# A change to a kernel

A Trainium2 kernel in raw Bass. Each change is traced through the code before it is run; then its result is given, and at the end why.

## The inputs

The reference program's inputs, by name, type and shape:

~~~text
x: float32 [32, 128, 1024]
ctx_4096: float32 [32, 128, 1024]
L0_xattn_Wq: float32 [64, 128]
L0_xattn_bq: float32 [64]
L0_xattn_Wk: float32 [64, 128]
L0_xattn_bk: float32 [64]
L0_xattn_Wv: float32 [128, 128]
L0_xattn_bv: float32 [128]
L0_ffn_weight: float32 [1024, 1024]
L0_ffn_bias: float32 [1024]
L0_ffn_gate_w: float32 [8, 1024]
L0_ffn_in_channel_scale: float32 [8, 1024]
L0_ffn_out_channel_scale: float32 [8, 1024]
L1_xattn_Wq: float32 [1024, 1024]
L1_xattn_bq: float32 [1024]
L1_xattn_Wk: float32 [1024, 1024]
L1_xattn_bk: float32 [1024]
L1_ffn_A: float32 [8, 16, 1024]
L1_ffn_B: float32 [8, 1024, 16]
L1_ffn_Wr: float32 [8, 1024]
L1_ffn_br: float32 [8]
~~~

## The kernel

This version passes the check below. Parts that the changes do not touch are left out, as marked.

~~~python
from contextlib import ExitStack
import concourse.bass as bass
from concourse import mybir
F32 = mybir.dt.float32
F32R = mybir.dt.float32r
ALU = mybir.AluOpType
ACT = mybir.ActivationFunctionType
AX_X = mybir.AxisListType.X
P = 128
HALF = 512
EPS = 1e-5
class Steps:
    def __init__(self, sem, per):
        self.sem, self.per = sem, per
# ... lines 15 to 22 left out
def build(nc, x, ctx_, wq0, bq0, wk0, bk0, wv0, bv0, w_ffn, b_ffn, gate, ics, ocs,
          wq1, bq1, wk1, bk1, a1, b1, wr1, br1, out):
    NB, S, D = x.shape
    DQK = wq0.shape[0]
# ... lines 27 to 29 left out
    T = D // P
    SCALE1 = float(D) ** -0.5
    LORA = 2.0 * E
    TS = T // 2
    assert S == P and HR == P and 2 * DQK == P and D == 2 * HALF
    top = ExitStack()
    with top:
        def sb(name, shape, dt=F32, stack=top):
            return stack.enter_context(nc.sbuf_tensor(name, shape, dt))
        def sem(name, stack=top):
            return stack.enter_context(nc.semaphore(name))
# ... lines 41 to 43 left out
        wqkT = sb("wqkT", [P, P])
# ... lines 45 to 58 left out
        with ExitStack() as before:
            ics_f = sb("ics_f", [96, D], F32, before)
            ocs_f = sb("ocs_f", [96, D], F32, before)
        ics3 = sb("ics3", [96, D], F32R)
        ocs3 = sb("ocs3", [96, D], F32R)
# ... lines 64 to 77 stand in the diff
        lowT = sb("lowT", [P, T, HR + E])
# ... lines 79 to 81 left out
        with ExitStack() as shared_memory:
            c_in = sb("c_in", [P, D], F32, shared_memory)
            xn = sb("xn", [P, D], F32, shared_memory)
        y_hi = sb("y_hi", [P, T, P], F32R)
        y_lo = sb("y_lo", [P, T, P], F32R)
        c_loaded = sem("c_loaded")
        xn_loaded = sem("xn_loaded")
        with ExitStack() as tmp:
# ... lines 90 to 98 left out
            STAGES = 4
            m_stage = sb("m_stage", [P, STAGES, HALF], F32R, tmp)
            bias_cols = sb("bias_cols", [P, 2 * T], F32, tmp)
            scale_hi = bias_rows[64:96, :]
            bank = [tmp.enter_context(nc.psum_tensor(f"setup{i}", [P, HALF], F32)) for i in range(8)]
# ... lines 104 to 124 left out
            m_hi_made = sem("m_hi_made", tmp)
# ... lines 126 to 130 left out
            m_stored = [sem(f"m_stored{i}", tmp) for i in range(STAGES)]
            f_order = list(range(TS, T)) + list(range(TS))
# ... lines 133 to 141 left out
            def columns(i):
                return slice((i % 2) * HALF, (i % 2 + 1) * HALF)
            def key_columns(ft):
                return slice((ft % TS) * P, (ft % TS + 1) * P)
            with nc.Block() as block:
                @block.sync
                def _(sp):
# ... lines 149 to 153 left out
                    for i in range(2):
                        sp.dma_start(wk_nat_late[:, i * TS:(i + 1) * TS, :],
                                     wk1[i * HALF:(i + 1) * HALF, 0:HALF].rearrange("(t p) f -> p t f", p=P)).then_inc(wk_late_in[i], 16)
# ... lines 157 to 168 left out
                    sp.dma_start(c_in[:, :], ctx_[0]).then_inc(c_loaded, 16)
                    sp.dma_start(xn[:, :], x[0]).then_inc(xn_loaded, 16)
                    for dst, src in ((bqk_col[0:DQK, :], bq0.unsqueeze(1)), (bqk_col[DQK:P, :], bk0.unsqueeze(1)),
                                     (bv_col[:, :], bv0.unsqueeze(1)), (br_rows[:, :], br1.partition_broadcast(P))):
# ... lines 173 to 181 stand in the diff
                        if (kind, i) == ("b", 1):
                            sp.wait_ge(scales_split, 6)
                            sp.dma_start(bias_rows[:, :], b_ffn.partition_broadcast(P)).then_inc(bias_rows_in, 16)
                        if (kind, i) == ("sign", T - 1):
# ... lines 186 to 192 stand in the diff
                def _(pool):
# ... lines 194 to 206 left out
                def _(act):
                    for t in range(T):
                        act.wait_ge(rows_in[t], 2 * 16)
                        nc.scalar.activation(wq_hi[:, t, :], wq_nat[:, t, :], ACT.Identity).then_inc(wq_hi_made, 1)
# ... lines 211 to 228 left out
                def _(dve):
# ... lines 230 to 272 left out
                    for n, (kind, i) in enumerate(groups):
# ... lines 274 to 288 left out
                        elif kind == "b":
                            turned = s[:, :].rearrange("q (t p) -> q t p", t=4)
                            hi, lo = (b[:, :].rearrange("q (p t) -> q t p", t=T)[:, 4 * i:4 * i + 4, :] for b in (bT_hi, bT_lo))
                            nc.vector.tensor_copy(hi, turned).then_inc(b_hi_made, 1)
                            dve.wait_ge(b_hi_made, i + 1)
                            last = nc.vector.tensor_tensor(lo, turned, hi.bitcast(F32), ALU.subtract)
                        elif kind == "bk_col":
                            nc.vector.tensor_copy(key_bias[:, :], s[:, 0:T])
                            last = nc.vector.tensor_copy(bqbk[:, :], s[:, T:T + 1])
# ... lines 298 to 304 stand in the diff
                            last = nc.vector.tensor_copy(query_bias[:, columns(i)], s[:, :])
                        last.then_inc(copied, 1)
                @block.tensor
                def _(pe):
                    mm = nc.tensor.matmul
# ... lines 310 to 402 left out
        q_hl = sb("q_hl", [P, D], F32R)
# ... lines 404 to 419 stand in the diff
        res = sb("res", [P, D])
        xnT = sb("xnT", [P, T, P])
        den_wide = xnT[:, 0:2, :].rearrange("p t c -> p (t c)")
# ... lines 423 to 450 left out
        def psum(name, shape):
            return top.enter_context(nc.psum_tensor(name, shape, F32))
        scores = [psum(f"scores{i}", [P, D]) for i in range(2)]
        acc = psum("acc", [P, D])
        shared = [psum(f"shared{i}", [P, HALF]) for i in range(2)]
# ... lines 456 to 461 left out
        normed = [sem(f"normed{i}") for i in range(4)]
        cT_done = sem("cT_done")
        qk_done = sem("qk_done")
# ... lines 465 to 467 left out
        kw_unit_done = sem("kw_unit_done")
        m_loaded = [sem(f"m_loaded{i}") for i in range(SLOTS)]
# ... lines 470 to 472 left out
        den_done = sem("den_done")
# ... lines 474 to 480 stand in the diff
        route_done = sem("route_done")
# ... lines 482 to 485 left out
        sc1_done = sem("sc1_done")
# ... lines 487 to 491 left out
        cT_hi_ready = sem("cT_hi_ready")
        cT_lo_ready = sem("cT_lo_ready")
# ... lines 494 to 500 left out
        kw_ready = sem("kw_ready")
# ... lines 502 to 505 left out
        p_summed = sem("p_summed")
# ... lines 507 to 513 stand in the diff
        biased = sem("biased")
# ... lines 515 to 540 left out
        TURN_NORM, TURN_EVICT, TURN_SOFT = 40, 4, 8
# ... lines 542 to 547 stand in the diff
            if isinstance(b, int):
# ... lines 549 to 566 stand in the diff
                        sp.dma_start(c_val[:, :], ctx_[c]).then_inc(val_loaded, 16)
# ... lines 568 to 587 stand in the diff
                        sp.dma_start(q_m[DQK:P, :].bitcast(F32), q_hl[0:DQK, :].bitcast(F32)).then_inc(doubled, 16)
                        sp.wait_ge(k_hi_ready, nth(2, b, 2))
                        sp.dma_start(k_hh[0:DQK, :].bitcast(F32), k_hh[DQK:P, :].bitcast(F32)).then_inc(doubled, 16)
# ... lines 591 to 597 stand in the diff
                iterations(sp, body)
                sp.wait_ge(stored, 16 * NB)
            @block.gpsimd
            def _(pool):
# ... lines 602 to 607 left out
                def norm_scale(i, b):
                    pool.wait_ge(var_ready[i], nth(1, b, 1))
                    pool.wait_ge(normed[i], nth(2, b - 1, 2) if i == 3 else nth(1, b - 1, 1))
                    pool_norm[i].begin(b)
# ... lines 612 to 618 stand in the diff
                        pool.wait_ge(out_ready, nth(2, c - 1, 2))
                        nc.gpsimd.tensor_tensor(res[:, :], x1[:, :], bias_rows[:, :], ALU.add).then_inc(biased, 1)
                    if chain:
                        norm_scale(2, c)
                    if prepare:
                        norm_scale(0, b)
                    if prepare and not attend:
                        constants()
                    if chain:
                        norm_scale(3, c)
                    if attend:
                        norm_scale(1, a)
                iterations(pool, body)
            @block.scalar
            def _(act):
                def normalize(i, b, to, src, columns=slice(0, D)):
                    act.wait_ge(shift_ready[i], nth(1, b, 1))
                    nc.scalar.activation(to[:, columns], src[:, columns], ACT.Identity, bias=shift[i][:, :],
                                         scale=rstd[i][:, :]).then_inc(normed[i], 1)
                def normalize_half(i, b, h, to, src):
                    act.wait_ge(shift_ready[i], nth(1, b, 1))
                    nc.scalar.activation(to[:, half(h)], src[:, half(h)], ACT.Identity, bias=shift[i][:, :],
                                         scale=rstd[i][:, :]).then_inc(normed[i], 1)
                def first_rows(c, banks):
                    act.wait_ge(xnT_done[1], nth(2, c, 1))
                    nc.scalar.activation(tile4(xnT, 0), banks[0], ACT.Identity).then_inc(xnT_a_ready[1], 1)
                    act.wait_ge(xnT_done[1], nth(2, c, 2))
                    nc.scalar.activation(tile4(xnT, 1), banks[1], ACT.Identity).then_inc(xnT_b_ready[1], 1)
                def evict_den(a, h):
                    act.wait_ge(den_turned, nth(2, a, h + 1))
                    act.wait_ge(x1_ready, nth(2, a - 1, 2))
                    nc.scalar.activation(den_rows[:, half(h)], scores[1][:, half(h)], ACT.Identity).then_inc(den_rows_ready, 1)
# ... lines 651 to 657 stand in the diff
                        normalize(1, c, xn_1, x1)
                        act.wait_ge(low_done, nth(1, c - 1, 1))
                        first_rows(c, (shared[0][:, :], shared[1][:, :]))
                    if chain:
                        act.wait_ge(gate_done, nth(1, c, 1))
                        nc.scalar.activation(gate_parts[:, :], shared[0][:, 0:P], ACT.Identity).then_inc(gate_parts_ready, 1)
                        act.wait_ge(r_max_ready, nth(1, c, 1))
                        nc.scalar.activation(r_exp[0][:, :], shared[0][:, P:P + E], ACT.Exp, bias=r_max[0][:, :],
                                             accum_out=r_sum[0][:, :]).then_inc(r_exp_ready, 1)
                        act.wait_ge(routeT_done, nth(1, c, 1))
# ... lines 668 to 676 stand in the diff
                            act.wait_ge(ffn_done, nth(2, c - 1, 2))
                            nc.scalar.activation(tile4(y_hi, h), tile4(xnT, h), ACT.Identity).then_inc(y_hi_ready, 1)
                    if chain:
                        for h in range(2):
                            act.wait_ge(oscale_done, nth(2, c, h + 1))
# ... lines 682 to 689 stand in the diff
                        if attend:
# ... lines 691 to 693 left out
                            nc.scalar.activation(prob[s % 2][:, :], scores[s % 2][:, :], ACT.Exp).then_inc(exp_ready, 1)
# ... lines 695 to 700 stand in the diff
                            nc.scalar.activation(p_hi[s % 2][:, :], prob[s % 2][:, :], ACT.Identity).then_inc(p_hi_ready, 1)
                        if chain and s == 3:
                            act.wait_ge(x2_ready, nth(2, c, 2))
                            normalize(2, c, xn_2, res, slice(0, D) if attend else half(0))
                        if chain and s == 6:
                            act_chain.begin(c)
                            act.wait_ge(s_max_ready, nth(1, c, 1))
                            act_chain.chain(act, nc.scalar.activation(r_bias[:, :], r_max[1][:, :], ACT.Identity, scale=SCALE1))
                            act_chain.end()
# ... lines 710 to 721 stand in the diff
                            nc.scalar.activation(q_hl[0:DQK, half(h)], scores[0][0:DQK, half(h)], ACT.Identity,
                                                 bias=bqk_col[0:DQK, :]).then_inc(q_hi_ready, 1)
                            nc.scalar.activation(k_hh[DQK:P, half(h)], scores[0][DQK:P, half(h)], ACT.Identity,
# ... lines 725 to 736 stand in the diff
# ... lines 737 to 744 left out
                    if chain:
                        act.wait_ge(sc1_done, nth(1, c, 1))
                        transposed_half(3, c)
                    if attend and not prepare:
                        act.wait_ge(xnT_done[3], nth(2, c, 2))
                        nc.scalar.activation(tile4(xnT, 1), shared[1][:, :], ACT.Identity).then_inc(xnT_b_ready[3], 1)
# ... lines 751 to 770 left out
            def _(dve):
# ... lines 772 to 809 left out
                def x1_half(a, h):
                    dve.wait_ge(den_rows_ready, nth(2, a, h + 1))
                    dve_attend.chain(dve, nc.vector.tensor_tensor(den_rows[:, half(h)], acc[:, half(h)], den_rows[:, half(h)], ALU.mult))
                    nc.vector.scalar_tensor_tensor(x1[:, half(h)], den_rows[:, half(h)], bv_col[:, :], x1[:, half(h)],
                                                   ALU.add, ALU.add).then_inc(x1_ready, 1)
                def y_remainder(c, h):
                    dve.wait_ge(y_hi_ready, nth(2, c, h + 1))
                    dve.wait_ge(ffn_done, nth(2, c - 1, 2))
                    nc.vector.tensor_tensor(tile4(y_lo, h), tile4(xnT, h), tile4(y_hi, h).bitcast(F32),
                                            ALU.subtract).then_inc(y_lo_ready, 1)
                def results(c, products):
                    dve.wait_ge(stored, nth(16, c - 1, 16))
                    dve.wait_ge(lora_scale_ready, nth(1, c, 1))
                    for h in range(2):
# ... lines 824 to 841 stand in the diff
# ... lines 842 to 896 left out
                    for s in range(T):
# ... lines 898 to 924 left out
                        if prepare and s == 3:
                            dve.wait_ge(xn_loaded, nth(16, b, 16))
                            dve_prepare.begin(b)
                            statistics(dve_prepare, 0, b, xn)
                            dve_prepare.end()
                        if chain and s == 4:
# ... lines 931 to 938 stand in the diff
                    if chain:
                        for h in (1, 0):
                            dve.wait_ge(att_done, nth(2, c, 2 - h))
                            nc.vector.scalar_tensor_tensor(res[:, half(h)], shared[h][:, :], r_inv[1][:, :], res[:, half(h)],
                                                           ALU.mult, ALU.add).then_inc(x3_ready, 1)
# ... lines 944 to 952 left out
                    if prepare:
                        for h in range(2):
# ... lines 955 to 957 left out
                            nc.vector.scalar_tensor_tensor(q_hl[DQK:P, half(h)], scores[0][0:DQK, half(h)], bqk_col[0:DQK, :],
                                                           q_hl[0:DQK, half(h)].bitcast(F32), ALU.add,
# ... lines 960 to 970 stand in the diff
# ... lines 971 to 1018 left out
            def _(pe):
                mm = nc.tensor.matmul
# ... lines 1021 to 1023 left out
                def transposes(h, src, semaphore, bank=None):
                    bank = shared[h][:, :] if bank is None else bank
                    for j in range(4):
                        t = 4 * h + j
                        last = nc.tensor.transpose(bank[:, j * P:(j + 1) * P], src[:, t * P:(t + 1) * P], ident[:, :])
                    last.then_inc(semaphore, 1)
# ... lines 1030 to 1034 left out
                def query_scores(a, t):
# ... lines 1036 to 1042 left out
                        pe.wait_ge(row_max, nth(8, a, t - 1))
# ... lines 1044 to 1061 stand in the diff
                def feed_forward(h, fs):
                    for f in fs:
                        mm(shared[h][:, :], y_hi[:, f, :], signT[:, f, half(h)], start=f == 0, stop=False)
                        last = mm(shared[h][:, :], y_lo[:, f, :], signT[:, f, half(h)], start=False, stop=f == T - 1)
# ... lines 1066 to 1094 left out
                def out_products(c, banks):
                    pe.wait_ge(lowT_hi_ready, nth(1, c, 1))
                    mm(banks[0], lowT_hi[:, :], bT_hi[:, half(0)], start=True, stop=False)
                    mm(banks[0], lowT_hi[:, :], bT_lo[:, half(0)], start=False, stop=False)
                    pe.wait_ge(lowT_lo_ready, nth(1, c, 1))
                    mm(banks[0], lowT_lo[:, :], bT_hi[:, half(0)], start=False, stop=True).then_inc(out_done, 1)
# ... lines 1101 to 1108 stand in the diff
                            query_scores(a, t)
                        if chain and attend and t == 1:
                            pe.wait_ge(normed[1], nth(1, c, 1))
                            for h in range(2):
# ... lines 1113 to 1119 stand in the diff
                                if r == 1:
# ... lines 1121 to 1143 left out
                            keep_busy(TURN_SOFT)
# ... lines 1145 to 1156 stand in the diff
                        pe.wait_ge(row_max, nth(8, a, 8))
                        nc.tensor.transpose(scores[0][0:T, 0:P], neg_max[:, :], ident[:, :]).then_inc(max_turned, 1)
# ... lines 1159 to 1178 left out
                    for s in range(T):
                        if attend and s + 2 < T:
                            key_scores(a, s + 2)
                        if chain and s == 3:
                            pe.wait_ge(normed[2], nth(1, c, 1))
# ... lines 1184 to 1187 left out
                        if chain and s == 4:
# ... lines 1189 to 1223 stand in the diff
                            for p, first in ((p_sum, True), (prob[1], False)):
                                for g in range(4):
# ... lines 1226 to 1235 stand in the diff
                        if attend:
# ... lines 1237 to 1249 left out
                    if chain:
                        for h in range(2):
                            if last_chain and h == 1:
# ... lines 1253 to 1259 stand in the diff
                        values(0, a)
# ... lines 1261 to 1263 left out
                    if chain:
                        pe.wait_ge(xnT_a_ready[3], nth(1, c, 1))
                        for f in range(T):
                            if f == TS:
                                pe.wait_ge(xnT_b_ready[3], nth(1, c, 1))
# ... lines 1269 to 1275 stand in the diff
                        keep_busy(TURN_SOFT)
                        pe.wait_ge(den_rows_ready, nth(2, a, 2))
                        pe.wait_ge(normed[1], nth(1, a, 1))
                        transposes(0, xn_1, xnT_done[1], scores[1][:, half(0)])
                        pe.wait_ge(other_half, 1)
                        transposes(1, xn_1, xnT_done[1], scores[1][:, half(1)])
                    if chain:
# ... lines 1283 to 1289 stand in the diff
_INS = ['x', 'ctx_4096', 'L0_xattn_Wq', 'L0_xattn_bq', 'L0_xattn_Wk', 'L0_xattn_bk', 'L0_xattn_Wv', 'L0_xattn_bv',
# ... lines 1291 to 1306 left out
~~~

## The check

Each version is built for the chip and then run in the instruction-level simulator with its race detector on. The run must end, and the outputs must be finite and agree with the reference within bounds. A version can fail by a data race, a semaphore race, a deadlock, NaN or inf, wrong values, a read of memory that it has not written, or a refusal by the build. The simulator fills memory that was never written with NaN and refuses most reads of bytes that still belong to an earlier tile. The race detector takes semaphore waits and drains, with what follows from them, as order. Queue order serves between TensorE's matmuls and transposes, except in the row-tile case below; on another engine it does not order a compute instruction's write after an earlier compute instruction's read, whatever the distance. It also counts as data races, when nothing orders them, two engines on one PSUM bank and 32-partition quadrant, reads included; two matmuls from different row tiles of one tiling mode into one bank and quadrant; and two Pool instructions in which different Q7 cores both read or both write the same 16 partitions, the cores being counted from each operand's start partition. A wait on an engine's compute instruction covers its earlier compute instructions. Most reads of SBUF or PSUM bytes last written under another tensor's name are refused, padding included.

## Change 1, to the kernel above

~~~diff
--- before.py
+++ after.py
@@ -64,14 +64,21 @@
         bias_rows = sb("bias_rows", [P, D])
         with ExitStack() as before:
             wk_hi = sb("wk_hi", [P, T, T, P], F32R, before)
-        m_hi = sb("m_hi", [P, T, D], F32R)
-        with ExitStack() as before:
-            wk_nat_late = sb("wk_nat_late", [P, T, HALF], F32, before)
-        with ExitStack() as before:
-            wk_lo_late = sb("wk_lo_late", [P, T, HALF], F32R, before)
+        with ExitStack() as whole:
+            m_hi = sb("m_hi", [P, T, D], F32R, whole)
+            with ExitStack() as before:
+                wk_nat_late = sb("wk_nat_late", [P, T, HALF], F32, before)
+            with ExitStack() as before:
+                wk_lo_late = sb("wk_lo_late", [P, T, HALF], F32R, before)
         SLOTS = 8
-        m_ring = sb("m_ring", [P, SLOTS, HALF], F32R)
-        m_low = nc.dram_tensor("m_low", [2 * T, P, HALF], F32, kind="Internal").ap()
+        UNITS = 16
+        m_ring = sb("m_ring", [P, SLOTS, 2, 2, P], F32R)
+        cT_hi = sb("cT_hi", [P, T, 2, P], F32R)
+        cT_lo = sb("cT_lo", [P, T, 2, P], F32R)
+        kwT = sb("kwT", [P, T, 2, P])
+        kw_first = sb("kw_first", [P, TS, 2, P])
+        c_odd = sb("c_odd", [P, D])
+        m_units = nc.dram_tensor("m_units", [2, TS, TS, P, 2, 2, P], F32, kind="Internal").ap()
         key_bias = sb("key_bias", [P, T])
         query_bias = sb("query_bias", [P, D])
         bqbk = sb("bqbk", [P, 1])
@@ -173,9 +180,15 @@
                         sp.dma_start(dst, src).then_inc(small_in, 16)
                     for n, (kind, i) in enumerate(groups):
                         if kind == "m":
+                            g = f_order[i // 2]
+                            sp.wait_ge(m_hi_made, i + 1)
+                            sp.dma_start(m_units[i % 2, :, g // 2, :, 0, g % 2, :].rearrange("f p c -> p f c"),
+                                         m_hi[:, g, columns(i)].rearrange("p (f c) -> p f c", f=TS).bitcast(F32)
+                                         ).then_inc(m_stored[i % STAGES], 16)
                             sp.wait_ge(copied, evicted_by_dve(n + 1))
-                            sp.dma_start(m_low[(i % 2) * T + f_order[i // 2]],
-                                         m_stage[:, i % STAGES, :].bitcast(F32)).then_inc(m_stored[i % STAGES], 16)
+                            sp.dma_start(m_units[i % 2, :, g // 2, :, 1, g % 2, :].rearrange("f p c -> p f c"),
+                                         m_stage[:, i % STAGES, :].rearrange("p (f c) -> p f c", f=TS).bitcast(F32)
+                                         ).then_inc(m_stored[i % STAGES], 16)
                         if (kind, i) == ("m", T - 1):
                             sp.wait_ge(filled, T)
                             sp.dma_start(wf_nat[:, :, :], w_ffn[0:HALF, :].rearrange("(t p) h -> p t h", p=P)).then_inc(wf_in, 16)
@@ -186,7 +199,7 @@
                             sp.wait_ge(filled, n + 1)
                             sp.dma_start(wf_nat[:, :, :], w_ffn[HALF:D, :].rearrange("(t p) h -> p t h", p=P)).then_inc(wf_in, 16)
                     for s in range(STAGES):
-                        sp.wait_ge(m_stored[s], 16 * 2 * T // STAGES)
+                        sp.wait_ge(m_stored[s], 32 * 2 * T // STAGES)
                     sp.wait_ge(bias_rows_in, 16)
                     sp.wait_ge(small_in, 9 * 16)
                 @block.gpsimd
@@ -298,7 +311,7 @@
                         elif kind == "m":
                             dve.wait_ge(m_hi_made, i + 1)
                             if i >= STAGES:
-                                dve.wait_ge(m_stored[i % STAGES], 16 * (i // STAGES))
+                                dve.wait_ge(m_stored[i % STAGES], 32 * (i // STAGES))
                             last = nc.vector.tensor_tensor(m_stage[:, i % STAGES, :], s[:, :],
                                                            m_hi[:, f_order[i // 2], columns(i)].bitcast(F32), ALU.subtract)
                         else:
@@ -404,16 +417,12 @@
         q_m = sb("q_m", [P, D], F32R)
         k_hh = sb("k_hh", [P, D], F32R)
         k_l1 = sb("k_l1", [P, D], F32R)
-        cT_hi = sb("cT_hi", [P, T, P], F32R)
-        cT_lo = sb("cT_lo", [P, T, P], F32R)
         neg_max = sb("neg_max", [P, T])
         prob = [sb(f"prob{i}", [P, D]) for i in range(2)]
         p_hi = [sb(f"p_hi{i}", [P, D], F32R) for i in range(2)]
         p_lo = [sb(f"p_lo{i}", [P, D], F32R) for i in range(2)]
         p_sum = sb("p_sum", [P, D])
         x1 = sb("x1", [P, D])
-        kw = x1
-        kwT = sb("kwT", [P, T, P])
         den_inv = sb("den_inv", [P, T])
         den_rows = prob[0]
         unread = prob[1]
@@ -474,7 +483,8 @@
         den_wide_ready = sem("den_wide_ready")
         den_cols_done = sem("den_cols_done")
         den_turned = sem("den_turned")
-        kwT_done = sem("kwT_done")
+        kw_moved = sem("kw_moved")
+        c_odd_loaded = sem("c_odd_loaded")
         xnT_done = [None] + [sem(f"xnT_done{i}") for i in (1, 2, 3)]
         gate_done = sem("gate_done")
         gate_parts_ready = sem("gate_parts_ready")
@@ -507,7 +517,6 @@
         den_inv_ready = sem("den_inv_ready")
         den_rows_ready = sem("den_rows_ready")
         x1_ready = sem("x1_ready")
-        kwT_ready = sem("kwT_ready")
         key_col_ready = sem("key_col_ready")
         xnT_a_ready = [None] + [sem(f"xnT_a_ready{i}") for i in (1, 2, 3)]
         xnT_b_ready = [None] + [sem(f"xnT_b_ready{i}") for i in (1, 2, 3)]
@@ -542,6 +551,12 @@
         KW_UNITS = (4, 5, 6, 7, 10, 11, 13, 14, 16)
         def half(h):
             return slice(h * HALF, (h + 1) * HALF)
+        def of_pair(buf, j, h):
+            return buf[:, 4 * h:4 * h + 4, j, :]
+        def bank4(bank):
+            return bank[:, :].rearrange("p (t c) -> p t c", t=4)
+        def turned_contexts(k, n):
+            return 2 * k + n
         def tile4(buf, h):
             return buf[:, 4 * h:4 * h + 4, :].rearrange("p t c -> p (t c)")
         def nth(per, b, n):
@@ -549,18 +564,21 @@
                 return max(0, per * min(b, NB - 1) + n)
             return b * per + n
         def iterations(engine, body):
-            for k in range(3):
-                body(k, True, k >= 1, k >= 2)
-            with engine.Fori(3, NB) as k:
-                body(k, True, True, True)
-            body(NB, False, True, True)
-            body(NB + 1, False, False, True)
+            for k in range(4):
+                body(k, k % 2, True, k >= 1, k >= 2)
+            with engine.Fori(4, NB - 1, 2) as k:
+                body(k, 0, True, True, True)
+                body(k + 1, 1, True, True, True)
+            body(NB, 0, False, True, True)
+            body(NB + 1, 1, False, False, True)
         with nc.Block() as block:
             @block.sync
             def _(sp):
-                def low_unit(u):
-                    sp.dma_start(m_ring[:, u % SLOTS, :].bitcast(F32), m_low[u]).then_inc(m_loaded[u % SLOTS], 16)
-                def body(k, prepare, attend, chain):
+                def key_unit(part, u):
+                    sp.dma_start(m_ring[:, u % SLOTS, :, :, :].rearrange("p e g c -> p (e g c)").bitcast(F32),
+                                 m_units[part, u // TS, u % TS].rearrange("p e g c -> p (e g c)")
+                                 ).then_inc(m_loaded[u % SLOTS], 16)
+                def body(k, odd, prepare, attend, chain):
                     b, a, c = k, k - 1, k - 2
                     if chain:
                         sp.wait_ge(att_done, nth(2, c - 1, 2))
@@ -568,20 +586,29 @@
                     if attend:
                         for u in range(12, 16):
                             sp.wait_ge(kw_unit_done, nth(16, a, u - SLOTS + 1))
-                            low_unit(u)
+                            key_unit(1 - odd, u)
+                    if prepare and not odd:
+                        sp.wait_ge(qk_done, nth(2, b - 1, 2))
+                        sp.dma_start(c_odd[:, :], ctx_[b + 1]).then_inc(c_odd_loaded, 16)
                     if prepare:
                         for u in range(SLOTS):
                             if attend:
                                 sp.wait_ge(kw_unit_done, nth(16, a, u + SLOTS + 1))
-                            low_unit(u)
+                            key_unit(odd, u)
                     if prepare and attend:
                         sp.wait_ge(ffn_done, nth(2, c, 2))
-                        sp.wait_ge(cT_done, nth(2, b - 1, 2))
-                        sp.dma_start(c_in[:, :], ctx_[b]).then_inc(c_loaded, 16)
+                        if not odd:
+                            sp.dma_start(c_in[:, :], ctx_[b]).then_inc(c_loaded, 16)
                         sp.wait_ge(v_done, nth(2, b - 1, 2))
                         sp.dma_start(xn[:, :], x[b]).then_inc(xn_loaded, 16)
-                    if attend:
-                        sp.wait_ge(kwT_done, nth(2, a, 2))
+                    if attend and odd:
+                        sp.wait_ge(kw_ready, nth(2, a, 2))
+                        sp.wait_ge(sc1_done, nth(1, c, 1))
+                        sp.dma_start(kwT[:, 0:TS, :, :].rearrange("p f j s -> p (f j s)"),
+                                     kw_first[:, :, :, :].rearrange("p f j s -> p (f j s)")).then_inc(kw_moved, 16)
+                    if attend:
+                        sp.wait_ge(biased, nth(1, c, 1))
+                        sp.wait_ge(normed[1], nth(1, c, 1))
                         sp.dma_start(x1[:, :], x[a]).then_inc(x1_loaded, 16)
                     if prepare:
                         sp.wait_ge(q_hi_ready, nth(2, b, 2))
@@ -591,7 +618,7 @@
                     if prepare:
                         for u in range(8, 12):
                             sp.wait_ge(kw_unit_done, nth(16, b, u - SLOTS + 1))
-                            low_unit(u)
+                            key_unit(odd, u)
                     if chain:
                         sp.wait_ge(out_ready, nth(2, c, 2))
                         sp.dma_start(out[c], result[:, :]).then_inc(stored, 16)
@@ -612,7 +639,7 @@
                     pool_norm[i].chain(pool, nc.gpsimd.tensor_tensor(rstd[i][:, :], var_eps[i][:, :], minus_half[:, :], ALU.pow))
                     nc.gpsimd.tensor_tensor(shift[i][:, :], neg_mean[i][:, :], rstd[i][:, :], ALU.mult).then_inc(shift_ready[i], 1)
                     pool_norm[i].end()
-                def body(k, prepare, attend, chain):
+                def body(k, odd, prepare, attend, chain):
                     b, a, c = k, k - 1, k - 2
                     if chain:
                         pool.wait_ge(x1_ready, nth(2, c, 2))
@@ -651,7 +678,22 @@
                 def transposed_half(i, c):
                     act.wait_ge(xnT_done[i], nth(2, c, 1))
                     nc.scalar.activation(tile4(xnT, 0), shared[0][:, :], ACT.Identity).then_inc(xnT_a_ready[i], 1)
-                def body(k, prepare, attend, chain):
+                def turned_keys(a, odd, h):
+                    act.wait_ge(kw_unit_done, nth(16, a, 8 * h + 8))
+                    if odd:
+                        act.wait_ge(sc1_done, nth(1, a - 2, 1))
+                    else:
+                        act.wait_ge(kw_moved, nth(8, a, 0))
+                    for f in range(2 * h, 2 * h + 2):
+                        to = kwT[:, TS + f, :, :] if odd else kw_first[:, f, :, :]
+                        last = nc.scalar.activation(to.rearrange("p j s -> p (j s)"), acc[:, f * 2 * P:(f + 1) * 2 * P], ACT.Identity,
+                                                    bias=key_bias[:, TS * odd + f:TS * odd + f + 1])
+                    last.then_inc(kw_ready, 1)
+                def context_rounded(k, j, h, n):
+                    act.wait_ge(cT_done, turned_contexts(k, n))
+                    act.wait_ge(kw_unit_done, nth(16, k - 1, 16))
+                    nc.scalar.activation(of_pair(cT_hi, j, h), bank4(shared[h]), ACT.Identity).then_inc(cT_hi_ready, 1)
+                def body(k, odd, prepare, attend, chain):
                     b, a, c = k, k - 1, k - 2
                     if chain and attend:
                         act.wait_ge(xnT_done[3], nth(2, c - 1, 2))
@@ -668,9 +710,7 @@
                         act.wait_ge(oscale_done, nth(2, c - 1, 2))
                         nc.scalar.activation(route3T[:, :], shared[1][0:96, 0:P], ACT.Identity).then_inc(routeT_ready, 1)
                     if attend:
-                        act.wait_ge(kw_unit_done, nth(16, a, 8))
-                        act.wait_ge(biased, nth(1, a - 1, 1))
-                        nc.scalar.activation(kw[:, half(0)], acc[:, half(0)], ACT.Identity).then_inc(kw_ready, 1)
+                        turned_keys(a, 1 - odd, 0)
                     if chain:
                         for h in range(2):
                             act.wait_ge(y_ready, nth(2, c, h + 1))
@@ -682,8 +722,7 @@
                             act.wait_ge(stored, nth(16, c - 1, 16))
                             nc.scalar.activation(oscale[:, half(h)], shared[h][:, :], ACT.Identity).then_inc(oscale_ready, 1)
                     if attend:
-                        act.wait_ge(kw_unit_done, nth(16, a, 16))
-                        nc.scalar.activation(kw[:, half(1)], acc[:, half(1)], ACT.Identity).then_inc(kw_ready, 1)
+                        turned_keys(a, 1 - odd, 1)
                     for s in range(T):
                         if chain and s == 1:
                             act.wait_ge(key_col_ready, nth(1, c, 1))
@@ -695,6 +734,8 @@
                         if chain and s == 4:
                             act.wait_ge(y_lo_ready, nth(2, c, 2))
                             transposed_half(2, c)
+                        if chain and prepare and not odd and s == 6:
+                            context_rounded(k, 1, 1, 1)
                         if attend:
                             act.wait_ge(exp_ready, nth(8, a, s + 1))
                             act.wait_ge(pv_done, nth(8, a, s - 1))
@@ -710,12 +751,15 @@
                             act.wait_ge(attnT_done, nth(1, c - 1, 1))
                             nc.scalar.activation(attn[:, :], shared[0][:, 0:P], ACT.Exp, bias=r_bias[:, :], scale=SCALE1,
                                                  accum_out=r_sum[1][:, :]).then_inc(attn_ready, 1)
-                        if prepare and attend and s == 6:
+                        if prepare and attend and s == 6 and (odd or not chain):
                             normalize(0, b, xn, xn)
                         if chain and s == 6:
                             act.wait_ge(attnT_done, nth(1, c, 1))
                             act.wait_ge(att_done, nth(2, c - 1, 2))
                             nc.scalar.activation(attnT[:, :], shared[1][:, 0:P], ACT.Identity).then_inc(attnT_ready, 1)
+                        if chain and prepare and not odd and s == 6:
+                            context_rounded(k, 1, 0, 2)
+                            normalize(0, b, xn, xn)
                     if prepare:
                         for h in range(2):
                             act.wait_ge(qk_done, nth(2, b, h + 1))
@@ -725,12 +769,12 @@
                                                  bias=bqk_col[DQK:P, :]).then_inc(k_hi_ready, 1)
                     if prepare and not attend:
                         normalize(0, b, xn, xn)
-                    if prepare:
-                        act.wait_ge(cT_done, nth(2, b, 1))
-                        act.wait_ge(kw_unit_done, nth(16, b - 1, 16))
-                        nc.scalar.activation(tile4(cT_hi, 0), shared[0][:, :], ACT.Identity).then_inc(cT_hi_ready, 1)
-                        act.wait_ge(cT_done, nth(2, b, 2))
-                        nc.scalar.activation(tile4(cT_hi, 1), shared[1][:, :], ACT.Identity).then_inc(cT_hi_ready, 1)
+                    if prepare and not attend:
+                        context_rounded(k, 1, 1, 1)
+                        context_rounded(k, 1, 0, 2)
+                    if prepare and not odd:
+                        context_rounded(k, 0, 0, 3)
+                        context_rounded(k, 0, 1, 4)
                     if attend and not prepare:
                         evict_den(a, 0)
                         evict_den(a, 1)
@@ -824,18 +868,16 @@
                         dve.wait_ge(out_done, nth(2, c, h + 1))
                         nc.vector.scalar_tensor_tensor(result[:, half(h)], products[h], r_inv[2][:, :], res[:, half(h)],
                                                        ALU.mult, ALU.add).then_inc(out_ready, 1)
-                def keys_turned(a, h):
-                    dve.wait_ge(sc1_done, nth(1, a - 1, 1))
-                    dve.wait_ge(kwT_done, nth(2, a, 2 - h))
-                    nc.vector.tensor_tensor(kwT[:, 4 * h:4 * h + 4, :], shared[h][:, :].rearrange("p (t c) -> p t c", t=4),
-                                            key_bias[:, 4 * h:4 * h + 4].unsqueeze(2).to_broadcast([P, 4, P]),
-                                            ALU.add).then_inc(kwT_ready, 1)
+                def context_remainder(k, j, h, n):
+                    dve.wait_ge(cT_hi_ready, turned_contexts(k, n))
+                    nc.vector.tensor_tensor(of_pair(cT_lo, j, h), bank4(shared[h]), of_pair(cT_hi, j, h).bitcast(F32),
+                                            ALU.subtract).then_inc(cT_lo_ready, 1)
                 def half_of_x2(c, h):
                     dve.wait_ge(ffn_done, nth(2, c, h + 1))
                     dve.wait_ge(oscale_ready, nth(2, c, h + 1))
                     dve_chain.chain(dve, nc.vector.tensor_tensor(oscale[:, half(h)], shared[h][:, :], oscale[:, half(h)], ALU.mult))
                     nc.vector.tensor_tensor(res[:, half(h)], res[:, half(h)], oscale[:, half(h)], ALU.add).then_inc(x2_ready, 1)
-                def body(k, prepare, attend, chain):
+                def body(k, odd, prepare, attend, chain):
                     b, a, c = k, k - 1, k - 2
                     if chain:
                         dve_chain.begin(c)
@@ -931,8 +973,8 @@
                             dve.wait_ge(sc1_done, nth(1, c, 1))
                             nc.vector.tensor_reduce(r_max[1][:, :], shared[0][:, 0:P], AX_X, ALU.max,
                                                     negate=True).then_inc(s_max_ready, 1)
-                        if attend and s in (4, 6):
-                            keys_turned(a, (6 - s) // 2)
+                        if chain and prepare and not odd and s in (5, 6):
+                            context_remainder(k, 1, 6 - s, s - 4)
                         if chain and s == 6:
                             dve.wait_ge(attn_ready, nth(1, c, 1))
                             dve_chain.chain(dve, nc.vector.reciprocal(r_inv[1][:, :], r_sum[1][:, :]))
@@ -960,11 +1002,12 @@
                                                            ALU.subtract).then_inc(q_ready, 1)
                     if attend and not prepare:
                         denominators_inverse(a)
-                    if prepare:
-                        for h in range(2):
-                            dve.wait_ge(cT_hi_ready, nth(2, b, h + 1))
-                            nc.vector.tensor_tensor(tile4(cT_lo, h), shared[h][:, :], tile4(cT_hi, h).bitcast(F32),
-                                                    ALU.subtract).then_inc(cT_lo_ready, 1)
+                    if prepare and not attend:
+                        context_remainder(k, 1, 1, 1)
+                        context_remainder(k, 1, 0, 2)
+                    if prepare and not odd:
+                        context_remainder(k, 0, 0, 3)
+                        context_remainder(k, 0, 1, 4)
                     if attend:
                         dve.wait_ge(pv_done, nth(8, a, 8))
                         dve.wait_ge(x1_loaded, nth(16, a, 16))
@@ -1044,18 +1087,23 @@
                     for h in range(2):
                         last = mm(scores[t % 2][:, half(h)], q_hl[:, t * P:(t + 1) * P], k_hh[:, half(h)], start=True, stop=True)
                     last.then_inc(maxscores_done, 1)
-                def keys_through_queries(a, units):
+                def keys_through_queries(a, odd, units):
                     for u in units:
-                        h, f = u // T, u % T
+                        f = u // TS
                         if u == 0:
                             pe.wait_ge(x1_ready, nth(2, a - 1, 2))
-                            pe.wait_ge(cT_hi_ready, nth(2, a, 2))
-                            pe.wait_ge(cT_lo_ready, nth(2, a, 2))
-                        mm(acc[:, half(h)], cT_hi[:, f, :], m_hi[:, f, half(h)], start=f == 0, stop=False)
-                        mm(acc[:, half(h)], cT_lo[:, f, :], m_hi[:, f, half(h)], start=False, stop=False)
+                            pe.wait_ge(cT_hi_ready, turned_contexts(a - odd, 4))
+                            pe.wait_ge(cT_lo_ready, turned_contexts(a - odd, 4))
                         pe.wait_ge(m_loaded[u % SLOTS], nth(32, a, 16 * (u // SLOTS + 1)))
-                        mm(acc[:, half(h)], cT_hi[:, f, :], m_ring[:, u % SLOTS, :], start=False,
-                           stop=f == T - 1).then_inc(kw_unit_done, 1)
+                        to = acc[:, f * 2 * P:(f + 1) * 2 * P]
+                        for j in range(2):
+                            g = 2 * (u % TS) + j
+                            hi, lo = m_ring[:, u % SLOTS, 0, j, :], m_ring[:, u % SLOTS, 1, j, :]
+                            rows_hi, rows_lo = (rows[:, g, :, :].rearrange("p j s -> p (j s)") for rows in (cT_hi, cT_lo))
+                            mm(to, hi, rows_hi, start=g == 0, stop=False)
+                            mm(to, hi, rows_lo, start=False, stop=False)
+                            last = mm(to, lo, rows_hi, start=False, stop=g == T - 1)
+                        last.then_inc(kw_unit_done, 1)
                 def out_scale(c, h):
                     pe.wait_ge(y_ready, nth(2, c, h + 1))
                     mm(shared[h][:, :], route3T[:, :], ocs3[:, half(h)], start=True, stop=True).then_inc(oscale_done, 1)
@@ -1101,8 +1149,9 @@
                     mm(banks[1], lowT_hi[:, :], bT_hi[:, half(1)], start=True, stop=False)
                     mm(banks[1], lowT_hi[:, :], bT_lo[:, half(1)], start=False, stop=False)
                     mm(banks[1], lowT_lo[:, :], bT_hi[:, half(1)], start=False, stop=True).then_inc(out_done, 1)
-                def body(k, prepare, attend, chain):
+                def body(k, odd, prepare, attend, chain):
                     b, a, c = k, k - 1, k - 2
+                    ahead = chain and prepare and not odd
                     last_chain = chain and not attend
                     for t in range(T):
                         if attend:
@@ -1113,7 +1162,7 @@
                                 pe.wait_ge(out_ready, nth(2, c - 1, h + 1))
                                 transposes(h, xn_1, xnT_done[1])
                         if attend and t == 2:
-                            keys_through_queries(a, range(KW_UNITS[2], KW_UNITS[3]))
+                            keys_through_queries(a, 1 - odd, range(KW_UNITS[2], KW_UNITS[3]))
                         if chain and t == 2:
                             pe.wait_ge(xnT_a_ready[1], nth(1, c, 1))
                             for r in range(2):
@@ -1145,12 +1194,12 @@
                         if chain and t == 6:
                             out_scale(c, 0)
                         if attend and t == 3:
-                            keys_through_queries(a, range(KW_UNITS[3], KW_UNITS[3] + 1))
+                            keys_through_queries(a, 1 - odd, range(KW_UNITS[3], KW_UNITS[3] + 1))
                         if chain and t == 3:
                             pe.wait_ge(gate_parts_ready, nth(1, c, 1))
                             mm(shared[0][:, P:P + E], gate_parts[:, :], fold[:, :], start=True, stop=True).then_inc(route_done, 1)
                         if attend and t != 2:
-                            keys_through_queries(a, range(KW_UNITS[t] + (t == 3), KW_UNITS[t + 1]))
+                            keys_through_queries(a, 1 - odd, range(KW_UNITS[t] + (t == 3), KW_UNITS[t + 1]))
                         if chain and t == 6:
                             out_scale(c, 1)
                     if attend:
@@ -1189,35 +1238,43 @@
                             if last_chain:
                                 keep_busy(TURN_EVICT)
                             pe.wait_ge(xnT_a_ready[2], nth(1, c, 1))
-                            pe.wait_ge(kwT_ready, nth(2, c, 2))
+                            if not odd:
+                                pe.wait_ge(kw_moved, nth(8, c, 16))
                             pe.wait_ge(key_col_ready, nth(1, c, 1))
                             for f in range(T):
                                 if f == TS:
                                     pe.wait_ge(xnT_b_ready[2], nth(1, c, 1))
-                                mm(shared[0][:, 0:P], xnT[:, f, :], kwT[:, f, :], start=f == 0, stop=False)
+                                mm(shared[0][:, 0:P], xnT[:, f, :], kwT[:, f, odd, :], start=f == 0, stop=False)
                             mm(shared[0][:, 0:P], key_col[:, :].to_broadcast([P, P]), ident[:, :], start=False,
                                stop=True).then_inc(sc1_done, 1)
-                        if attend and s == 4:
-                            transposes(1, kw, kwT_done)
+                        if ahead and s == 4:
+                            pe.wait_ge(c_odd_loaded, nth(8, b, 16))
+                            transposes(1, c_odd, cT_done)
                         if chain and s == 6:
                             if last_chain:
                                 keep_busy(TURN_SOFT)
                             pe.wait_ge(attn_ready, nth(1, c, 1))
-                            pe.wait_ge(kwT_ready, nth(2, a, 1))
+                            if ahead:
+                                pe.wait_ge(cT_lo_ready, turned_contexts(b, 1))
                             nc.tensor.transpose(shared[1][:, 0:P], attn[:, :], ident[:, :]).then_inc(attnT_done, 1)
-                        if attend and s == 6:
-                            transposes(0, kw, kwT_done)
+                        if ahead and s == 6:
+                            transposes(0, c_odd, cT_done)
                         if chain and s == 7:
                             pe.wait_ge(attnT_ready, nth(1, c, 1))
                             pe.wait_ge(val_loaded, nth(16, c, 16))
                             mm(shared[1][:, :], attnT[:, :], c_val[:, half(1)], start=True, stop=True).then_inc(att_done, 1)
-                            pe.wait_ge(kwT_ready, nth(2, a, 2))
+                            if ahead:
+                                pe.wait_ge(cT_lo_ready, turned_contexts(b, 2))
                             mm(shared[0][:, :], attnT[:, :], c_val[:, half(0)], start=True, stop=True).then_inc(att_done, 1)
                         if prepare and s == 7:
-                            pe.wait_ge(c_loaded, nth(16, b, 16))
+                            if odd:
+                                pe.wait_ge(c_odd_loaded, nth(8, b, 8))
+                            else:
+                                pe.wait_ge(c_loaded, nth(8, b, 16))
                             pe.wait_ge(exp_ready, nth(8, a, 7))
                             for h in range(2):
-                                mm(scores[0][:, half(h)], wqkT[:, :], c_in[:, half(h)], start=True, stop=True).then_inc(qk_done, 1)
+                                mm(scores[0][:, half(h)], wqkT[:, :], (c_odd if odd else c_in)[:, half(h)],
+                                   start=True, stop=True).then_inc(qk_done, 1)
                         if attend and s == 7:
                             pe.wait_ge(p_summed, nth(6, a, 6))
                             pe.wait_ge(exp_ready, nth(8, a, 8))
@@ -1226,10 +1283,15 @@
                                     last = mm(scores[1][32 * g:32 * g + 32, 0:2 * P], ones[:, :], p[:, g * 2 * P:(g + 1) * 2 * P],
                                               start=first, stop=not first, tile_position=(0, 32 * g))
                             last.then_inc(den_done, 1)
-                        if prepare and s == 7:
+                        if prepare and not attend and s == 7:
+                            pe.wait_ge(c_odd_loaded, 16)
+                            transposes(1, c_odd, cT_done)
+                            transposes(0, c_odd, cT_done)
+                        if prepare and not odd and s == 7:
                             pe.wait_ge(x3_ready, nth(2, c, 2))
-                            pe.wait_ge(kwT_ready, nth(2, a, 2))
                             for h in range(2):
+                                if not attend:
+                                    pe.wait_ge(cT_lo_ready, 2 - h)
                                 transposes(h, c_in, cT_done)
                         if attend and s == 7 and prepare:
                             denominator_columns(a)
@@ -1253,7 +1315,8 @@
                                 pe.wait_ge(other_half, 3)
                             else:
                                 pe.wait_ge(normed[3], nth(2, c, h + 1))
-                            pe.wait_ge(cT_lo_ready, nth(2, b, h + 1))
+                            if prepare and not odd:
+                                pe.wait_ge(cT_lo_ready, turned_contexts(b, 3 + h))
                             transposes(h, xn_3, xnT_done[3])
                     if prepare:
                         pe.wait_ge(normed[0], nth(1, b, 1))
@@ -1269,7 +1332,7 @@
                             last = mm(shared[0][:, 0:HR + E], xnT[:, f, :], lowT[:, f, :], start=f == 0, stop=f == T - 1)
                         last.then_inc(low_done, 1)
                     if prepare:
-                        keys_through_queries(b, range(0, 3))
+                        keys_through_queries(b, odd, range(0, 3))
                     if last_chain:
                         keep_busy(TURN_SOFT)
                     if attend and not prepare:
@@ -1283,7 +1346,7 @@
                         pe.wait_ge(low_ready, nth(1, c, 1))
                         nc.tensor.transpose(shared[1][:, 0:P], low[:, :], ident[:, :]).then_inc(lowT_done, 1)
                     if prepare:
-                        keys_through_queries(b, range(3, KW_UNITS[0]))
+                        keys_through_queries(b, odd, range(3, KW_UNITS[0]))
                     if chain and not (attend and not prepare):
                         out_products(c, (shared[0][:, :], shared[1][:, :]))
                 iterations(pe, body)
~~~

### Trace

1. Hunks, in diff order.
 - Allocation: `m_hi`, `wk_nat_late` and `wk_lo_late` go into a stack closed at once. `m_ring` is reshaped; `cT_hi`, `cT_lo`, `kwT`, `kw_first`, `c_odd` and DRAM `m_units` are new here.
 - Setup SP: per "m" group, two DMAs (hi from `m_hi`, lo from `m_stage`) both raise `m_stored[i % STAGES]`. The final wait and the DVE wait go from 16 to 32 per use.
 - Later SBUF: old `cT_*`, `kw`, `kwT` go. Semaphores: `kwT_done` and `kwT_ready` go; `kw_moved` and `c_odd_loaded` come.
 - Helpers and `iterations`: an `odd` flag and a Fori of step 2.
 - SP body: `key_unit`, `c_odd` load, `c_in` load on even k only, `kw_first` to `kwT` move, new waits for `x1`.
 - ACT: `turned_keys`, `context_rounded`. DVE: `context_remainder` replaces `keys_turned`.
 - PE: `keys_through_queries` forms the turned product directly; transposes of `c_odd`; changed waits on `shared`.

2. Space. With T = 8, `m_hi` is 32 KiB per partition. The new `m_ring` is 8*2*2*128*4 = 16 KiB and `cT_hi` + `cT_lo` are 8 + 8 KiB, so 32 KiB in all. `kwT` 8 + `kw_first` 4 + `c_odd` 4 = 16 KiB, the size of the old ring. Later 12 KiB is removed. No growth.

3. Does `m_hi` memory get reused too early? `m_ring`, `cT_*` and `c_odd` are written only in the second Block. Setup SP waits `m_stored[s], 32 * 2 * T // STAGES` = 128 per semaphore: 4 groups times 32. All stores are counted by then.

4. Unit layout. `m_units[i % 2, :, g // 2, :, e, g % 2, :]` is (column half, f, row pair, p, hi/lo, row in pair, c). The load takes `m_units[part, u // TS, u % TS]`, and PE uses `f = u // TS`, `g = 2 * (u % TS) + j`. These agree. u = 0..3 gives f = 0 and g = 0..7; u = 15 gives f = 3 and g = 6, 7.

5. PSUM. Each f takes 256 columns of `acc`; f = 0, 1 share a bank. `start=g == 0` of f = 1 clears the bank's bits, but f = 0 is complete and the data stays, as the Trainium skill's PSUM page states. ACT reads bank 0 after unit 8, when PE is on bank 1. Closed.

6. Pair counts. Even k = 0, 2: `turned_contexts(k, 4)` gives 4, 8, with four increments per pair. `c_odd_loaded` at even b: 8b + 16 = 16, 32; at odd b: 8b + 8 = 16, 32. `c_loaded` at b = 0, 2: 16, 32. `kw_moved`: ACT at a = 2 wants 16, PE at c = 0 wants 16, c = 2 wants 32. All are right.

7. Is `kwT` complete at sc1 for even c? The first half is covered by `pe.wait_ge(kw_moved, nth(8, c, 16))`. The second half is written by ACT in the same body before the s loop, and `xnT_a_ready[2]` comes from a later ACT instruction, so that wait covers it. Overwrites: the move waits for the odd context's `sc1_done`, and `turned_keys` waits `sc1_done` of `a - 2`. Closed.

8. `shared` on even k with chain. At s = 4, `transposes(1, c_odd, ...)` follows sc1, which waited `xnT_b_ready[2]`. At s = 6 PE waits `cT_lo_ready` 2b+1 before the transpose of `attn` into `shared[1]`, and `transposes(0, ...)` follows `attn_ready`. At s = 7 `shared[0]` waits for 2b+2. Both readers are covered, as DVE waits on `cT_hi_ready`.

9. Deadlock question: DVE at s = 5 waits for ACT at s = 6. ACT needs `cT_done` 2k+1 (PE s = 4) and earlier softmax work. The new DVE call stands late in the s body; lines 898 to 924, before it, are left out and carry the softmax remainders. Nothing printed closes a cycle.

10. `c_in` lies under `y_hi`. The `c_in` load waits `ffn_done` of c. The next `y_hi` write on ACT follows `context_rounded(k, 0, ...)`, which waited for `cT_done` 2k+4. `c_odd` is reloaded after `qk_done` of b-1. `x1` is reloaded after `biased` and `normed[1]` of c. Closed.

11. Now `m_stored`. Per group, SP runs:
 `sp.wait_ge(m_hi_made, i + 1)`, hi DMA `.then_inc(m_stored[i % STAGES], 16)`, `sp.wait_ge(copied, evicted_by_dve(n + 1))`, lo DMA with the same increment.
 DVE runs `dve.wait_ge(m_stored[i % STAGES], 32 * (i // STAGES))` and then writes `m_stage[:, i % STAGES, :]`.
 For i = 0: hi(0) and lo(0) on `m_stored[0]`; likewise i = 1..3 on the others. For i = 4, DVE waits for 32, meant as hi(0) + lo(0).

12. Can another increment meet that wait? hi(4) also raises `m_stored[0]`. SP issues it once lo(3) is issued and `m_hi_made` is 5. It does not wait for DVE's group 4 or for `m_stored[0]`. Passing SP's `copied` wait for i = 3 needs only DVE's subtract of group 3, which has no `m_stored` wait since `i >= STAGES` is false.

13. Does `m_hi_made` = 5 imply that lo(0) has landed? `m_hi` has a place of its own per group, so it needs no stage. The producer of `m_hi_made` and its waits are left out; nothing printed ties it to `m_stored`, and DVE itself waits on `m_hi_made` first and on `m_stored` second. So 16 from hi(0) and a mix of increments from lo(0) and hi(4) can reach 32 while lo(0) still reads `m_stage[:, 0, :]`.

14. Does being on one SP queue help? The Trainium skill's page on DMA bandwidth and descriptors says completion is not FIFO per issuing engine. It also says that two DMAs in flight on one semaphore can let a wait pass before the earlier has fully landed. That is this case. Before the change, the lo DMA of group i was the only increment, and it was issued after DVE had waited for group i - 4, so the count was exact. The same flaw recurs later: with i = 8, a wait for 64 can be met by hi(8) in place of lo(4).

15. Other semaphores with several DMAs: `m_loaded` is guarded by `kw_unit_done` before each reload, and `kw_moved` and `c_odd_loaded` have one DMA in flight between consumers. These are exact.

16. Weighing. The pairing logic, layout and counts of the main loop hold in the printed lines. The one fault is `m_stored`: a wait that hi(i) can meet in place of lo(i - 4), first at i = 4 in setup, before any main-loop work. The resulting hazard is DVE overwriting a stage under a DMA read, but the root is an ambiguous wait, so a semaphore race is the likely first report. A detector that took DMAs of one queue as finishing in order would let it through.

Verdict before the run: it fails with a semaphore race (chance of passing: 22 in 100).

### Result

The version failed with a semaphore race.

~~~text
SemaphoreRace: SP (I-109) increments semaphore 137:m_stored0 from 32 to 48 and is not ordered after DVE (I-453)'s wait for it >= 32, which can be met by SP (I-93) (incremented it to 16), SP (I-95) (incremented it to 32) and also by SP (I-95) (incremented it to 32) and this update: on hardware the wait may pass after either.
~~~

## Trying a fix

Steps 12 and 13 found this. I-93 and I-95 are group 0's hi and lo stores, I-109 is hi(4), and I-453 is DVE's wait for 32 on `m_stored0`. Each hi store must be issued after DVE's wait of its own group, which SP's `copied` wait already gives.

~~~diff
--- before.py
+++ after.py
@@ -183,8 +183,8 @@
                             g = f_order[i // 2]
                             sp.wait_ge(m_hi_made, i + 1)
+                            sp.wait_ge(copied, evicted_by_dve(n + 1))
                             sp.dma_start(m_units[i % 2, :, g // 2, :, 0, g % 2, :].rearrange("f p c -> p f c"),
                                          m_hi[:, g, columns(i)].rearrange("p (f c) -> p f c", f=TS).bitcast(F32)
                                          ).then_inc(m_stored[i % STAGES], 16)
-                            sp.wait_ge(copied, evicted_by_dve(n + 1))
                             sp.dma_start(m_units[i % 2, :, g // 2, :, 1, g % 2, :].rearrange("f p c -> p f c"),
                                          m_stage[:, i % STAGES, :].rearrange("p (f c) -> p f c", f=TS).bitcast(F32)
~~~

DVE raises `copied` for group i only after its `m_stored` wait, so both stores of group i now increment after that wait, and 32 per use is exact. SP waits for nothing it did not already wait for, and of the stores DVE's group i waits only for those up to group i - 4, so no new cycle arises, and no space or count changes. The remaining risk is a second fault in the main loop, which this stop in setup hid; the printed pair counts and reuse waits there appear sound. Chance of passing: 75 in 100.

The patched version passed the check.

The run confirms that putting both stores behind `copied` cures the fault in the simulator; the patched version was not run on a chip. It gives up the overlap of a group's `m_hi` store with DVE's subtract of that group. "Each hi store must be issued after DVE's wait" is too wide: groups 0 to 3 have no such wait, and a separate semaphore for the `m_hi` stores would serve too. That `evicted_by_dve(n + 1)` counts the group's own subtract rests on lines left out; the clean run agrees with it. The check asks for no other change.

## Why change 1 failed

A wait for at least a count is exact when an increment that it does not count is ordered after the wait, or after the increments that it does count. The early `m_hi` store of a slot's next use was ordered after neither. Before the change, the only store of a group came after `sp.wait_ge(copied, evicted_by_dve(n + 1))`, and so after DVE's wait.

A chip is exposed too: by the Trainium skill's DMA page, two DMAs in flight on one semaphore can let a wait pass before the earlier one has landed. Where the late one is the `m_stage` store, DVE could then overwrite a stage still being read (not run).

The trace in hindsight. The verdict before the run was right. Steps 11 to 14 decided it and hold: two increments per group, the wait for 32 at i = 4, and the early `m_hi` store of group 4.

Step 13 left open whether `m_hi_made`, whose producer is left out, might be tied to `m_stored`; the message settles that group 4's increment is not ordered after the wait. Step 9 rested on lines left out; the patched version, which keeps that main loop, settles its deadlock doubt for the simulator. Step 15's view of the other semaphores is likewise borne out there.

To carry over. When a second DMA is added to a slot's completion semaphore and the threshold doubled, check that each increment of the next use, the first DMA's included, is ordered after the consumer's wait for the previous use, or after the increments that this wait counts.
